# A change to a kernel

A Trainium2 kernel in Tile. Each change is traced through the code before it is run; then its result is given, and at the end why.

## The inputs

The reference program's inputs, by name, type and shape:

~~~text
L0_attn_x: float32 [1, 2048, 128]
L0_attn_Wq: float32 [128, 128]
L0_attn_bq: float32 [128]
L0_attn_Wk: float32 [128, 128]
L0_attn_bk: float32 [128]
L0_attn_Wv: float32 [128, 128]
L0_attn_bv: float32 [128]
L0_attn_Wo: float32 [128, 128]
L0_attn_bo: float32 [128]
L0_attn_U: float32 [8, 8]
L0_attn_V: float32 [8, 8]
L0_ffn_Wqkv: float32 [6, 128, 3072]
L0_ffn_q_scale: float32 [6, 64]
L0_ffn_k_scale: float32 [6, 64]
L0_ffn_Wo: float32 [6, 1024, 128]
L0_ffn_ln_g: float32 [6, 128]
L0_ffn_ln_b: float32 [6, 128]
L0_ffn_W1: float32 [6, 128, 682]
L0_ffn_b1: float32 [6, 682]
L0_ffn_W2: float32 [6, 341, 128]
L0_ffn_b2: float32 [6, 128]
~~~

## The kernel

This version passes the check below.

~~~python
from contextlib import ExitStack
import concourse.bass as bass
import concourse.tile as tile
from concourse import mybir
from concourse.masks import make_identity
from concourse._compat import with_exitstack
F32 = mybir.dt.float32
F32R = mybir.dt.float32r
AF = mybir.ActivationFunctionType
ALU = mybir.AluOpType
AX = mybir.AxisListType
PSUM = bass.MemoryType.PSUM
DRAM = bass.MemoryType.DRAM
T = 2048
D = 128
NH = 16
DEPTH = 6
TS = 256
NS = T // TS
NG = 4
ACT_SET = "natural_log_exp_and_others"
def bc(ap, n):
    return ap.unsqueeze(len(ap.shape)).to_broadcast(list(ap.shape) + [n])
def bmid(ap, n):
    return ap.unsqueeze(1).to_broadcast([ap.shape[0], n, ap.shape[1]])
def pin_exp_tables(tc):
    tc.keep_in_program_order(tc.nc.scalar.preload_act_table_set(ACT_SET))
def rsqrt_small(nc, pool, out, s, shape, tag):
    t = pool.tile(shape, F32, tag=tag + "t", name="rs_t")
    r = pool.tile(shape, F32, tag=tag + "r", name="rs_r")
    nc.scalar.activation(t, s, AF.Ln)
    nc.scalar.activation(r, t, AF.Exp, scale=-0.5)
    nc.vector.tensor_tensor(t, r, s, ALU.mult)
    nc.vector.scalar_tensor_tensor(t, t, -0.5, r, ALU.mult, ALU.mult)
    nc.vector.scalar_tensor_tensor(out, t, 1.5, r, ALU.add, ALU.mult)
def global_attention(tc, io, const, xn_T, aout):
    nc = tc.nc
    with ExitStack() as ctx:
        w = ctx.enter_context(tc.tile_pool(name="a_w", bufs=1))
        big = ctx.enter_context(tc.tile_pool(name="a_big", bufs=1))
        stk = ctx.enter_context(tc.tile_pool(name="a_stk", bufs=1))
        pp = ctx.enter_context(tc.tile_pool(name="a_p", bufs=10))
        sm = ctx.enter_context(tc.tile_pool(name="a_sm", bufs=2))
        ps_mx = ctx.enter_context(tc.tile_pool(name="a_psmx", bufs=2, space=PSUM))
        ps_st = ctx.enter_context(tc.tile_pool(name="a_psst", bufs=3, space=PSUM))
        ps_y = ctx.enter_context(tc.tile_pool(name="a_psy", bufs=1, space=PSUM))
        ident = const["ident"]
        wt = {}
        for n in ("wq", "wk", "wv", "wo", "vbd", "utbd"):
            wt[n] = w.tile([128, 128], F32, name=n)
            nc.sync.dma_start(out=wt[n], in_=io[n])
        bias = w.tile([128, 4], F32, name="bias")
        for i, n in enumerate(("bq", "bk", "bv")):
            nc.sync.dma_start(out=bias[:, i : i + 1], in_=io[n].rearrange("(p o) -> p o", o=1))
        bo = w.tile([128, 128], F32, name="bo")
        nc.sync.dma_start(out=bo, in_=io["bo"].partition_broadcast(128))
        xn = big.tile([128, 16, 128], F32, name="x_nat")
        nc.sync.dma_start(out=xn, in_=io["x"][0].rearrange("(c p) d -> p c d", p=128))
        zero = w.tile([16, 128], F32, name="zero")
        nc.gpsimd.memset(zero, 0.0)
        ones = w.tile([16, 128], F32, name="ones")
        nc.gpsimd.memset(ones, 1.0)
        qs, ks = [], []
        for i in range(3):
            a = stk.tile([128, T], F32R, name=f"qs{i}")
            b = stk.tile([128, T], F32R, name=f"ks{i}")
            nc.gpsimd.memset(a.bitcast(F32), 0.0)
            nc.gpsimd.memset(b.bitcast(F32), 0.0)
            nc.sync.dma_start(out=b[32:33, :].rearrange("o (a b) -> o a b", a=16).bitcast(F32), in_=ones)
            qs.append(a)
            ks.append(b)
        zv = big.tile([128, 16, NH, 32], F32, name="zv")
        nc.gpsimd.memset(zv, 0.0)
        nc.vector.memset(zv[:, :, :, 8:9], 1.0)
        zsp = {}
        for i, n in enumerate(("wq", "wk", "wv")):
            for b in range(4):
                cols = bass.ts(b, 512)
                p1 = ps_mx.tile([128, 2, 512], F32, tag="mx", name="p1")
                nc.tensor.matmul(p1[:, 0, :], wt[n], xn_T[:, cols], start=True, stop=True)
                lin = sm.tile([128, 512], F32, tag="lin", name="lin")
                nc.scalar.activation(lin, p1[:, 0, :], AF.Identity, bias=bias[:, i : i + 1])
                if n == "wv":
                    p2 = ps_st.tile([128, 512], F32, tag="st", name="p2")
                    for c in range(4):
                        nc.tensor.matmul(p2[:, bass.ts(c, 128)], lin[:, bass.ts(c, 128)], wt["vbd"], start=True, stop=True)
                    nc.vector.tensor_copy(
                        zv[:, 4 * b : 4 * b + 4, :, 0:8],
                        p2.rearrange("p (c h r) -> p c h r", c=4, h=NH),
                    )
                else:
                    if b == 0:
                        zsp[n] = (
                            big.tile([128, T], F32R, name=n + "_h"),
                            big.tile([128, T], F32R, name=n + "_l"),
                        )
                    zh, zl = zsp[n]
                    p2 = ps_st.tile([128, 512], F32, tag="st", name="p2")
                    nc.tensor.matmul(p2, wt["vbd"], lin, start=True, stop=True)
                    nc.scalar.copy(zh[:, cols], p2)
                    nc.vector.tensor_tensor(zl[:, cols], p2, zh[:, cols].bitcast(F32), ALU.subtract)
        yT = big.tile([128, T], F32, name="yT")
        sums = big.tile([NH, T], F32, name="sums")
        mrow = {}
        def load_stacks(h):
            q, k = qs[h % 3], ks[h % 3]
            r = slice(8 * h, 8 * h + 8)
            qh, ql = zsp["wq"]
            kh, kl = zsp["wk"]
            nc.sync.dma_start(out=q[32:33, :].rearrange("o (a b) -> o a b", a=16).bitcast(F32), in_=zero)
            for j, (a, b) in enumerate(((qh, kh), (qh, kl), (ql, kh), (ql, kl))):
                nc.sync.dma_start(out=q[8 * j : 8 * j + 8, :].bitcast(F32), in_=a[r, :].bitcast(F32))
                nc.scalar.dma_start(out=k[8 * j : 8 * j + 8, :].bitcast(F32), in_=b[r, :].bitcast(F32))
            mrow[h] = sm.tile([128, 16, 2], F32, tag="m2", name="m2")
        def max_step(h, qt):
            q, k = qs[h % 3], ks[h % 3]
            for hf in range(2):
                s = ps_mx.tile([128, 2, 512], F32, tag="mx", name="s")
                for j in range(2):
                    nc.tensor.matmul(
                        s[:, j, :], q[:, bass.ts(qt, 128)], k[:, bass.ts(2 * hf + j, 512)], start=True, stop=True
                    )
                nc.vector.tensor_reduce(mrow[h][:, qt, hf : hf + 1], s.rearrange("p a b -> p (a b)"), AX.X, ALU.max)
        def finish_max(h):
            m = sm.tile([128, 16], F32, tag="m", name="m")
            nc.vector.tensor_reduce(m, mrow[h], AX.X, ALU.max)
            mt = ps_st.tile([128, 512], F32, tag="st", name="mt")
            nc.tensor.transpose(mt[0:16, 0:128], m, ident)
            nm = sm.tile([16, 128], F32R, tag="nm", name="nm")
            nc.scalar.activation(nm, mt[0:16, 0:128], AF.Copy, scale=-1.0)
            nc.sync.dma_start(out=qs[h % 3][32:33, :].rearrange("o (a b) -> o a b", a=16).bitcast(F32), in_=nm.bitcast(F32))
        ys = {}
        pts = {}
        def exp_step(h, kb):
            q, k = qs[h % 3], ks[h % 3]
            for qb in range(4):
                st = ps_st.tile([128, 512], F32, tag="st", name="st")
                nc.tensor.matmul(st, k[:, bass.ts(kb, 128)], q[:, bass.ts(qb, 512)], start=True, stop=True)
                p = pp.tile([128, 512], F32, tag="p", name="p")
                nc.scalar.activation(p, st, AF.Exp, scale=float(1.0 / 8.0**0.5))
                pts[h, kb, qb] = p
        def value_step(h, kb):
            if kb == 0:
                ys[h] = ps_y.tile([128, 512], F32, tag="y", name="y")
            for qb in range(4):
                nc.tensor.matmul(
                    ys[h][32 * qb : 32 * qb + 32, :], zv[:, kb, h, :], pts.pop((h, kb, qb)),
                    start=(kb == 0), stop=(kb == 15),
                )
        def finish_exp(h):
            y = sm.tile([128, 512], F32, tag="ysb", name="ysb")
            nc.vector.tensor_copy(y, ys[h])
            for qb in range(4):
                cols = bass.ts(qb, 512)
                nc.sync.dma_start(out=yT[8 * h : 8 * h + 8, cols], in_=y[32 * qb : 32 * qb + 8, :])
                nc.sync.dma_start(out=sums[h : h + 1, cols], in_=y[32 * qb + 8 : 32 * qb + 9, :])
        LAG = 19
        load_stacks(0)
        for t in range(16 * NH + LAG + 1):
            h, i = divmod(t, 16)
            if h < NH:
                if i == 4 and h + 1 < NH:
                    load_stacks(h + 1)
                max_step(h, i)
                if i == 15:
                    finish_max(h)
            h, i = divmod(t - LAG, 16)
            if 0 <= h < NH:
                exp_step(h, i)
            h, i = divmod(t - LAG - 1, 16)
            if 0 <= h < NH:
                value_step(h, i)
                if i == 15:
                    finish_exp(h)
        dp = ctx.enter_context(tc.tile_pool(name="a_dram", bufs=1, space=DRAM))
        sd = dp.tile([NH, T], F32, name="sd")
        rd = dp.tile([NH, T], F32, name="rd")
        nc.sync.dma_start(out=sd, in_=sums)
        sp = sm.tile([128, 256], F32, tag="sp", name="sp")
        nc.sync.dma_start(out=sp, in_=sd.rearrange("h (a b) -> (h a) b", a=8))
        rp = sm.tile([128, 256], F32, tag="rp", name="rp")
        nc.vector.reciprocal(rp, sp)
        nc.sync.dma_start(out=rd.rearrange("h (a b) -> (h a) b", a=8), in_=rp)
        rb = big.tile([128, T], F32, name="rb")
        for h in range(NH):
            nc.sync.dma_start(out=rb[8 * h : 8 * h + 8, :], in_=rd[h].partition_broadcast(8))
        nc.vector.tensor_tensor(yT, yT, rb, ALU.mult)
        for b in range(4):
            cols = bass.ts(b, 512)
            p1 = ps_st.tile([128, 512], F32, tag="st", name="p1")
            nc.tensor.matmul(p1, wt["utbd"], yT[:, cols], start=True, stop=True)
            yu = sm.tile([128, 512], F32, tag="lin", name="yu")
            nc.scalar.copy(yu, p1)
            p2 = ps_st.tile([128, 4, 128], F32, tag="st", name="p2")
            for c in range(4):
                nc.tensor.matmul(p2[:, c, :], yu[:, bass.ts(c, 128)], wt["wo"], start=True, stop=True)
            o = sm.tile([128, 4, 128], F32, tag="ao", name="ao")
            nc.vector.tensor_tensor(o, p2, xn[:, 4 * b : 4 * b + 4, :], ALU.add)
            nc.gpsimd.tensor_tensor(o, o, bmid(bo, 4), ALU.add)
            nc.sync.dma_start(out=aout[:, 4 * b : 4 * b + 4, :], in_=o)
class LocalStack:
    def __init__(self, tc, ctx, io, const, xa, aout, out):
        self.tc, self.nc, self.io, self.c = tc, tc.nc, io, const
        self.xa, self.aout, self.out = xa, aout, out
        nc = tc.nc
        def pool(name, bufs, **kw):
            return ctx.enter_context(tc.tile_pool(name=name, bufs=bufs, **kw))
        self.p1 = pool("b1", 1)
        self.p2 = pool("b2", 2)
        self.p3 = pool("b3", 3)
        self.pu = pool("bu", 6)
        self.psq = pool("bsq", 4)
        self.pot = pool("bot", 2)
        self.pj = pool("b_pj", 3, space=PSUM)
        self.pS = pool("b_s", 1, space=PSUM)
        self.pT = pool("b_t", 2, space=PSUM)
        self.pO = pool("b_o", 1, space=PSUM)
        self.pA = pool("b_acc", 1, space=PSUM)
        self.pd = pool("b_dram", 2, space=DRAM)
        self.xb = self.p1.tile([128, T + 1], F32, name="xb")
        nc.vector.memset(self.xb[64:128, 0:1], 0.0)
        self.kbd, self.vbd = [], []
        for i in range(2):
            k = self.p1.tile([128, 2, 2, TS + 32], F32, name=f"kbd{i}")
            v = self.p1.tile([128, 2, 8, 130], F32, name=f"vbd{i}")
            (nc.gpsimd if i else nc.vector).memset(k, 0.0)
            (nc.gpsimd if i else nc.vector).memset(v, 0.0)
            for j in range(2):
                nc.vector.memset(v[64 * j : 64 * j + 64, :, :, 128 + j : 129 + j], 1.0)
            self.kbd.append(k)
            self.vbd.append(v)
        self.kro = [self.p1.tile([128, 2, TS + 32], F32, name=f"kro{g}") for g in range(NG)]
        self.rk = []
        for i in range(2):
            t = self.p1.tile([64, TS], F32R, name=f"rk{i}")
            nc.gpsimd.memset(t.bitcast(F32), 0.0)
            self.rk.append(t)
        self.zrow = self.p1.tile([32, 256], F32, name="zrow")
        nc.gpsimd.memset(self.zrow, 0.0)
        self.wq = {}
        self.wl = {}
        self.st = {}
    def split(self, dst_h, dst_l, src):
        nc = self.nc
        nc.scalar.copy(dst_h, src)
        nc.gpsimd.tensor_tensor(dst_l, src, dst_h.bitcast(F32), ALU.subtract)
    def load_qkv(self, L, g):
        nc = self.nc
        raw = self.p1.tile([128, 768], F32, tag="wraw", name="wraw")
        nc.sync.dma_start(out=raw, in_=self.io["wqkv"][L, :, g, :])
        wh = self.p1.tile([128, 768], F32R, tag=f"wh{g}", name="wh")
        wl = self.p1.tile([128, 768], F32R, tag=f"wl{g}", name="wl")
        self.split(wh, wl, raw)
        self.wq[L, g] = (wh, wl)
    def load_vec(self, L):
        nc, io = self.nc, self.io
        v = self.p2.tile([128, 13], F32, tag="vec", name="vec")
        nc.sync.dma_start(out=v, in_=io["vec"][L])
        self.st["vec", L] = v
    def load_wo(self, L):
        nc, io = self.nc, self.io
        wh = self.p1.tile([128, 8, 128], F32R, tag="woh", name="woh")
        wl = self.p1.tile([128, 8, 128], F32R, tag="wol", name="wol")
        for i in range(2):
            raw = self.p1.tile([128, 4, 128], F32, tag="wraw", name="wraw")
            nc.sync.dma_start(out=raw, in_=io["wo6"][L, :, 4 * i : 4 * i + 4, :])
            self.split(wh[:, 4 * i : 4 * i + 4, :], wl[:, 4 * i : 4 * i + 4, :], raw)
        self.wl["wo", L] = (wh, wl)
    def load_w1(self, L):
        nc, io = self.nc, self.io
        raw = self.p1.tile([128, 768], F32, tag="wraw", name="wraw")
        nc.sync.dma_start(out=raw, in_=io["w1"][L])
        w1h = self.p1.tile([128, 768], F32R, tag="w1h", name="w1h")
        w1l = self.p1.tile([128, 768], F32R, tag="w1l", name="w1l")
        self.split(w1h, w1l, raw)
        self.wl["w1", L] = (w1h, w1l)
    def load_w2(self, L):
        nc, io = self.nc, self.io
        w2 = self.p2.tile([128, 3, 128], F32, tag="w2", name="w2")
        nc.sync.dma_start(out=w2, in_=io["w2"][L])
        self.wl["w2", L] = w2
    def vec(self, L, i):
        return self.st["vec", L][:, i : i + 1]
    def proj_in(self, L, s):
        nc = self.nc
        cols = slice(s * TS, (s + 1) * TS)
        xh = self.p2.tile([128, TS], F32R, tag="xh", name="xh")
        xl = self.p2.tile([128, TS], F32R, tag="xl", name="xl")
        nc.scalar.copy(xh, self.xa[:, cols])
        nc.vector.tensor_tensor(xl, self.xa[:, cols], xh.bitcast(F32), ALU.subtract)
        self.st["x", L, s] = (xh, xl)
        tab = self.p2.tile([128, 4, TS], F32, tag="rope", name="rope")
        nc.sync.dma_start(out=tab, in_=self.io["rope"][:, s, :, :])
        self.st["tab", L, s] = tab
    def proj_qk(self, L, s, g, t):
        nc = self.nc
        xh, xl = self.st["x", L, s]
        wh, wl = self.wq[L, g]
        if t == 0:
            self.st["sq", L, s, g] = self.psq.tile([128, 2, 2, TS], F32, tag="sq", name="sq")
            self.st["u", L, s, g] = self.pu.tile([128, 2, 2, TS], F32, tag="u", name="u")
        ps = self.pj.tile([128, 2, TS], F32, tag="pj", name="ps_qk")
        for p in range(2):
            c = slice(256 * t + 128 * p, 256 * t + 128 * p + 128)
            for i, (a, b) in enumerate(((wh, xh), (wl, xh), (wh, xl))):
                nc.tensor.matmul(ps[:, p, :], a[:, c], b, start=(i == 0), stop=(i == 2))
        nc.scalar.activation(self.st["u", L, s, g][:, t, :, :], ps, AF.Copy, scale=self.vec(L, t))
        nc.scalar.activation(self.st["sq", L, s, g][:, t, :, :], ps, AF.Square)
    def proj_v(self, L, s, g):
        nc = self.nc
        xh, xl = self.st["x", L, s]
        wh, wl = self.wq[L, g]
        ps = self.pj.tile([128, 2, 256], F32, tag="pj", name="ps_v")
        for t in range(2):
            for i, (a, b) in enumerate(((xh, wh), (xh, wl), (xl, wh))):
                nc.tensor.matmul(ps[:, t, :], a[:, bass.ts(t, 128)], b[:, 512:768], start=(i == 0), stop=(i == 2))
        vn = self.p2.tile([128, 2, 256], F32, tag="vn", name="vn")
        nc.scalar.copy(vn, ps)
        if s == 0:
            self.st["vd", L, g] = self.pd.tile([T + 32, 256], F32, tag=f"vd{g}", name=f"vd{g}_{L}")
            nc.sync.dma_start(out=self.st["vd", L, g][0:32, :], in_=self.zrow)
        vd = self.st["vd", L, g]
        nc.sync.dma_start(
            out=vd[32 + s * TS : 32 + (s + 1) * TS, :].rearrange("(t p) e -> p t e", p=128), in_=vn
        )
    def norm_a(self, L, s):
        nc = self.nc
        ps = self.pj.tile([128, 2, TS], F32, tag="pj", name="ps_n")
        for t in range(2):
            for p in range(2):
                for g in range(NG):
                    nc.tensor.matmul(
                        ps[32 * g : 32 * g + 32, t, :], self.c["sel"][:, p, :], self.st["sq", L, s, g][:, t, p, :],
                        start=(p == 0), stop=(p == 1),
                    )
        self.st["nps", L, s] = ps
    def norm_b(self, L, s):
        nc = self.nc
        ps = self.st["nps", L, s]
        ssq = self.p1.tile([128, 2, TS], F32, tag="ssq", name="ssq")
        nc.scalar.copy(ssq, ps)
        pt = self.pT.tile([128, 4, 128], F32, tag="pt", name="pt_n")
        for t in range(2):
            for i in range(2):
                nc.tensor.transpose(pt[:, 2 * t + i, :], ssq[:, t, bass.ts(i, 128)], self.c["ident"])
        sn = self.p2.tile([128, 4, 4, 4], F32, tag="sn", name="sn")
        nc.vector.tensor_scalar(
            sn, pt.rearrange("p a (g j) -> p a g j", g=4)[:, :, :, 0:4], 1e-24, None, ALU.max
        )
        r = self.p3.tile([128, 4, 4, 4], F32, tag="rn", name="rn")
        rsqrt_small(nc, self.p2, r, sn, [128, 4, 4, 4], "rn")
        self.st["r", L, s] = r
        pk = self.pT.tile([128, 4, 128], F32, tag="pt", name="pt_k")
        for i in range(2):
            nc.tensor.transpose(pk[0:16, i, :], r[:, 2 + i, :, :].rearrange("p g j -> p (g j)"), self.c["ident"])
        rk = self.rk[s % 2]
        pkf = pk[0:16, 0:2, :].rearrange("p a b -> p (a b)")
        nc.scalar.copy(rk[0:16, :], pkf)
        nc.vector.tensor_tensor(rk[32:48, :], pkf, rk[0:16, :].bitcast(F32), ALU.subtract)
    def rotate(self, L, s, g):
        nc = self.nc
        u = self.st["u", L, s, g]
        ur = self.p2.tile([128, 2, 2, TS], F32, tag="ur", name="ur")
        for b in range(4):
            o = b ^ 1
            nc.sync.dma_start(out=ur[32 * b : 32 * b + 32], in_=u[32 * o : 32 * o + 32])
        self.st["ur", L, s, g] = ur
    def rope(self, L, s, g):
        nc = self.nc
        tab = self.st["tab", L, s]
        u, ur = self.st["u", L, s, g], self.st["ur", L, s, g]
        rb = self.pT.tile([128, 2, TS], F32, tag="pt", name="pt_r")
        for p in range(2):
            nc.tensor.matmul(rb[:, p, :], self.c["selk"][:, 2 * g + p, :], self.rk[s % 2], start=True, stop=True)
        kro = self.kro[g]
        qro = self.p2.tile([128, 2, TS], F32, tag="qro", name="qro")
        if s == 0:
            nc.gpsimd.memset(kro[:, :, 0:32], 0.0)
        else:
            nc.gpsimd.tensor_scalar(kro[:, :, 0:32], kro[:, :, TS : TS + 32], self.c["halo"], None, ALU.mult)
        for t in (1, 0):
            nc.vector.tensor_tensor(u[:, t], u[:, t], bmid(tab[:, 2 * t, :], 2), ALU.mult)
            eng = nc.vector if t else nc.gpsimd
            eng.tensor_tensor(ur[:, t], ur[:, t], bmid(tab[:, 2 * t + 1, :], 2), ALU.mult)
        nc.gpsimd.tensor_tensor(u[:, 1], u[:, 1], ur[:, 1], ALU.add)
        nc.vector.tensor_tensor(kro[:, :, 32 : 32 + TS], u[:, 1], rb, ALU.mult)
        nc.gpsimd.tensor_tensor(qro, u[:, 0], ur[:, 0], ALU.add)
        kbd = self.kbd[(s * NG + g) % 2]
        for j in range(2):
            nc.sync.dma_start(out=kbd[64 * j : 64 * j + 64, :, j, :], in_=kro[64 * j : 64 * j + 64, :, :])
        self.st["qro", L, s, g] = qro
    def load_v(self, L, s, g):
        nc = self.nc
        vbd = self.vbd[(s * NG + g) % 2]
        vd = self.st["vd", L, g]
        for j in range(2):
            for p in range(2):
                src = vd[s * TS : s * TS + 64, 64 * (2 * p + j) : 64 * (2 * p + j) + 64]
                src = bass.AP(src.tensor, src.offset, [[256, 64], [32 * 256, 8], [1, 64]])
                nc.sync.dma_start(out=vbd[64 * j : 64 * j + 64, p, :, 64 * j : 64 * j + 64], in_=src)
    def scores(self, L, s, g):
        nc = self.nc
        kbd = self.kbd[(s * NG + g) % 2]
        qro = self.st["qro", L, s, g]
        r = self.st["r", L, s]
        S = self.pS.tile([128, 2, 256], F32, tag="S", name="S")
        for i in range(2):
            for p in range(2):
                for w in range(4):
                    W = 4 * i + w
                    nc.tensor.matmul(
                        S[32 * w : 32 * w + 32, i, bass.ts(p, 128)],
                        qro[:, p, 32 * W : 32 * W + 32],
                        kbd[:, p, :, 32 * W : 32 * W + 64],
                        start=True, stop=True,
                    )
        P = self.p2.tile([128, 8, 64], F32, tag="P", name="P")
        m = self.p2.tile([128, 8], F32, tag="mx", name="mx")
        rq = self.p2.tile([128, 2, 4], F32, tag="rq", name="rq")
        nc.vector.tensor_copy(rq, r[:, 0:2, g, :])
        nc.vector.tensor_tensor(
            P, S.rearrange("p a (h k) -> p (a h) k", h=4), bc(rq.rearrange("p a h -> p (a h)"), 64), ALU.mult
        )
        mask = self.c["mask"]
        if s == 0:
            nc.gpsimd.tensor_tensor(P[:, 0:4, :], P[:, 0:4, :], bmid(mask[:, 0, :], 4), ALU.add)
            nc.gpsimd.tensor_tensor(P[:, 4:8, :], P[:, 4:8, :], bmid(mask[:, 1, :], 4), ALU.add)
        else:
            nc.gpsimd.tensor_tensor(P, P, bmid(mask[:, 1, :], 8), ALU.add)
        nc.vector.tensor_reduce(m, P, AX.X, ALU.max)
        nc.gpsimd.tensor_tensor(P, P, bc(m, 64), ALU.subtract)
        nc.scalar.activation(P, P, AF.Exp, scale=8.0)
        self.st["P", L, s, g] = P
    def ptrans(self, L, s, g):
        nc = self.nc
        P = self.st["P", L, s, g]
        pt = self.pT.tile([128, 2, 2, 128], F32, tag="pt", name="pt_p")
        for i in range(2):
            for k in range(2):
                nc.tensor.transpose(
                    pt[:, i, k, :], P[:, 4 * i + 2 * k : 4 * i + 2 * k + 2, :].rearrange("p h x -> p (h x)"), self.c["ident"]
                )
        PT = self.p2.tile([128, 2, 2, 128], F32, tag="PT", name="PT")
        nc.scalar.copy(PT, pt)
        self.st["PT", L, s, g] = PT
        self.st["O", L, s, g] = self.p2.tile([128, 2, 256], F32, tag="O", name="O")
    def values(self, L, s, g, i):
        nc = self.nc
        PT, O = self.st["PT", L, s, g], self.st["O", L, s, g]
        vbd = self.vbd[(s * NG + g) % 2]
        ps = self.pO.tile([128, 2, 130], F32, tag="o", name="ps_o")
        for p in range(2):
            for w in range(4):
                nc.tensor.matmul(
                    ps[32 * w : 32 * w + 32, p, :],
                    PT[:, i, p, 32 * w : 32 * w + 32],
                    vbd[:, p, 4 * i + w, :],
                    start=True, stop=True,
                )
        rs = self.p2.tile([128, 2, 2], F32, tag="rs", name="rs")
        nc.vector.reciprocal(rs, ps[:, :, 128:130])
        nc.vector.tensor_tensor(
            O[:, i, :].rearrange("p (a h e) -> p a h e", a=2, h=2),
            ps[:, :, 0:128].rearrange("p a (h e) -> p a h e", h=2),
            bc(rs, 64), ALU.mult,
        )
    def otrans(self, L, s, g):
        nc = self.nc
        O = self.st["O", L, s, g]
        pt = self.pT.tile([128, 2, 2, 128], F32, tag="pt", name="pt_o")
        for c in range(2):
            for i in range(2):
                nc.tensor.transpose(pt[:, c, i, :], O[:, i, bass.ts(c, 128)], self.c["ident"])
        oh = self.pot.tile([128, 2, TS], F32R, tag="oh", name="oh")
        ol = self.pot.tile([128, 2, TS], F32R, tag="ol", name="ol")
        ptc = pt.rearrange("p c i q -> p c (i q)")
        nc.scalar.copy(oh, ptc)
        nc.vector.tensor_tensor(ol, ptc, oh.bitcast(F32), ALU.subtract)
        self.st["OT", L, s, g] = (oh, ol)
    def wo_part(self, L, s, g):
        nc = self.nc
        if g == 0:
            self.st["acc", L, s] = self.pA.tile([128, TS], F32, tag="acc", name="ps_wo")
        ps = self.st["acc", L, s]
        wh, wl = self.wl["wo", L]
        oh, ol = self.st["OT", L, s, g]
        for c in range(2):
            for i, (a, b) in enumerate(((wh, oh), (wl, oh), (wh, ol))):
                nc.tensor.matmul(
                    ps, a[:, 2 * g + c, :], b[:, c, :],
                    start=(g == 0 and c == 0 and i == 0), stop=(g == 3 and c == 1 and i == 2),
                )
    def post_a(self, L, s):
        nc = self.nc
        t0 = s * TS
        ps = self.st["acc", L, s]
        xa, xb = self.xa, self.xb
        nc.vector.tensor_tensor(xb[0:64, t0 : t0 + TS], ps[0:64, :], xa[0:64, t0 : t0 + TS], ALU.add)
        nc.vector.tensor_tensor(
            xb[64:128, t0 + 1 : t0 + TS + 1], ps[64:128, :], xa[64:128, t0 + 1 : t0 + TS + 1], ALU.add
        )
        xs = xb[:, t0 : t0 + TS]
        pm = self.pj.tile([128, 2, TS], F32, tag="pj", name="ps_m")
        nc.tensor.matmul(pm[:, 0, :], self.c["mean"], xs, start=True, stop=True)
        xc = self.p2.tile([128, TS], F32, tag="xc", name="xc")
        nc.vector.tensor_tensor(xc, xs, pm[:, 0, :], ALU.subtract)
        x2 = self.p1.tile([128, TS], F32, tag="x2", name="x2")
        nc.gpsimd.tensor_tensor(x2, xc, xc, ALU.mult)
        self.st["ln", L, s] = (xc, x2)
    def post_b(self, L, s):
        nc = self.nc
        xc, x2 = self.st["ln", L, s]
        pv = self.pT.tile([128, 4, 128], F32, tag="pt", name="pt_v")
        for i in range(2):
            nc.tensor.matmul(pv[:, 0, 2 * i : 2 * i + 2], x2[:, bass.ts(i, 128)], self.c["mean"][:, 0:2], start=True, stop=True)
        va = self.p2.tile([128, 4], F32, tag="va", name="va")
        nc.vector.tensor_scalar(va, pv[:, 0, 0:4], 1e-5, None, ALU.add)
        rr = self.p2.tile([128, 4], F32, tag="rr", name="rr")
        rsqrt_small(nc, self.p2, rr, va, [128, 4], "ln")
        self.st["rr", L, s] = rr
    def post_c(self, L, s):
        nc = self.nc
        xc, _ = self.st["ln", L, s]
        rr = self.st["rr", L, s]
        pr = self.pT.tile([128, 4, 128], F32, tag="pt", name="pt_rr")
        for i in range(2):
            nc.tensor.transpose(pr[:, i, :], rr[:, 2 * i : 2 * i + 1].to_broadcast([128, 128]), self.c["ident"])
        nc.vector.tensor_tensor(xc, xc, pr[:, 0:2, :].rearrange("p a b -> p (a b)"), ALU.mult)
        nc.vector.tensor_scalar(xc, xc, self.vec(L, 4), self.vec(L, 5), ALU.mult, ALU.add)
        nh = self.p2.tile([128, TS], F32R, tag="nh", name="nh")
        nl = self.p2.tile([128, TS], F32R, tag="nl", name="nl")
        self.split(nh, nl, xc)
        self.st["n", L, s] = (nh, nl)
    def w1_part(self, L, s, part):
        nc = self.nc
        nh, nl = self.st["n", L, s]
        w1h, w1l = self.wl["w1", L]
        if part == 1:
            self.st["gate", L, s] = self.p1.tile([128, 3, TS], F32, tag="gate", name="gate")
        gate = self.st["gate", L, s]
        for c in range(3):
            ph = self.pj.tile([128, 2, TS], F32, tag="pj", name="ps_h")
            col = slice(256 * c + 128 * part, 256 * c + 128 * part + 128)
            for i, (a, b) in enumerate(((w1h, nh), (w1l, nh), (w1h, nl))):
                nc.tensor.matmul(ph[:, 0, :], a[:, col], b, start=(i == 0), stop=(i == 2))
            if part == 1:
                nc.vector.tensor_scalar(gate[:, c, :], ph[:, 0, :], self.vec(L, 10 + c), None, ALU.add)
            else:
                nc.vector.scalar_tensor_tensor(
                    gate[:, c, :], ph[:, 0, :], self.vec(L, 7 + c), gate[:, c, :], ALU.add, ALU.mult
                )
        if part == 1:
            nc.scalar.activation(gate, gate, AF.Gelu)
            pin_exp_tables(self.tc)
    def w2_part(self, L, s):
        nc = self.nc
        t0 = s * TS
        w2, hid = self.wl["w2", L], self.st["gate", L, s]
        xa, xb = self.xa, self.xb
        po = self.pj.tile([128, 2, TS], F32, tag="pj", name="ps_w2")
        for c in range(3):
            nc.tensor.matmul(po[:, 0, :], w2[:, c, :], hid[:, c, :], start=(c == 0), stop=(c == 2))
        last = L == DEPTH - 1
        if last:
            xf = self.p1.tile([128, TS], F32, tag="x2", name="xf")
        for lo, sh in ((0, 0), (64, 1)):
            p = slice(lo, lo + 64)
            src = slice(t0 + sh, t0 + sh + TS)
            nc.vector.scalar_tensor_tensor(
                xf[p, :] if last else xa[p, src], po[p, 0, :], self.st["vec", L][p, 6:7], xb[p, src], ALU.add, ALU.add
            )
        if last:
            af = self.p1.tile([128, 2, 128], F32, tag="af", name="af")
            nc.sync.dma_start(out=af, in_=self.aout[:, 2 * s : 2 * s + 2, :])
            pf = self.pT.tile([128, 4, 128], F32, tag="pt", name="pt_f")
            for i in range(2):
                nc.tensor.transpose(pf[:, i, :], xf[:, bass.ts(i, 128)], self.c["ident"])
            nc.vector.tensor_tensor(af, pf[:, 0:2, :], af, ALU.add)
            nc.sync.dma_start(
                out=self.out[0, t0 : t0 + TS, :].rearrange("(c p) d -> p c d", p=128), in_=af
            )
    def run(self):
        njob = DEPTH * NS * NG
        AHEAD = 6
        def at(j, lag, g=None):
            j -= lag
            if not 0 <= j < njob:
                return None
            n, gg = divmod(j, NG)
            if g is not None and gg != g:
                return None
            return divmod(n, NS) + (gg,)
        def emit(x, f, *args):
            if x:
                f(*x, *args)
        def emit2(x, f, *args):
            if x:
                f(x[0], x[1], *args)
        for j in range(-AHEAD - 1, njob + 9):
            a = at(j, -AHEAD)
            nxt = at(j, -AHEAD - 1)
            if nxt and nxt[1] == 0:
                if nxt[2] == 0:
                    self.load_vec(nxt[0])
                self.load_qkv(nxt[0], nxt[2])
            if a and a[2] == 0:
                self.proj_in(a[0], a[1])
            w = at(j, 2, 0)
            if w and w[1] == 0:
                self.load_wo(w[0])
            w = at(j, 6, 0)
            if w and w[1] == 0:
                self.load_w1(w[0])
                self.load_w2(w[0])
            emit2(at(j, -5, 3), self.norm_a)
            emit(at(j, -2), self.rotate)
            emit(at(j, -1), self.rope)
            emit(at(j, 0), self.scores)
            emit(at(j, 1), self.ptrans)
            emit2(at(j, 5, 3), self.post_b)
            emit(a, self.proj_qk, 0)
            emit(at(j, 1), self.values, 0)
            emit(a, self.proj_qk, 1)
            emit2(at(j, 6, 3), self.w1_part, 1)
            emit(at(j, 1), self.values, 1)
            emit(at(j, -1), self.load_v)
            emit2(at(j, -5, 3), self.norm_b)
            emit(a, self.proj_v)
            emit(at(j, 2), self.otrans)
            emit2(at(j, 7, 3), self.w1_part, 0)
            emit2(at(j, 5, 3), self.post_c)
            emit(at(j, 3), self.wo_part)
            emit2(at(j, 8, 3), self.w2_part)
            emit2(at(j, 4, 3), self.post_a)
@with_exitstack
def build(ctx, tc, io, out):
    nc = tc.nc
    cp = ctx.enter_context(tc.tile_pool(name="const", bufs=1))
    keep = ctx.enter_context(tc.tile_pool(name="keep", bufs=1))
    dk = ctx.enter_context(tc.tile_pool(name="dkeep", bufs=1, space=DRAM))
    const = {}
    ident = cp.tile([128, 128], F32, name="ident")
    make_identity(nc, ident)
    const["ident"] = ident
    selk = cp.tile([64, 2 * NG, 128], F32R, name="selk")
    with tc.tile_pool(name="selk", bufs=1) as sp:
        selkf = sp.tile([64, 2 * NG, 128], F32, name="selkf")
        nc.sync.dma_start(out=selkf, in_=io["selk"])
        nc.scalar.copy(selk, selkf)
    const["selk"] = selk
    mean = cp.tile([128, 128], F32, name="mean")
    nc.gpsimd.memset(mean, 1.0 / 128.0)
    const["mean"] = mean
    sel = cp.tile([128, 2, 32], F32, name="sel")
    nc.sync.dma_start(out=sel, in_=io["sel"])
    const["sel"] = sel
    halo = cp.tile([128, 1], F32, name="halo")
    nc.sync.dma_start(out=halo, in_=io["halo"])
    const["halo"] = halo
    mask = cp.tile([128, 2, 64], F32, name="mask")
    nc.sync.dma_start(out=mask, in_=io["mask"])
    const["mask"] = mask
    xa = keep.tile([128, T + 1], F32, name="xa")
    nc.vector.memset(xa[64:128, 0:1], 0.0)
    aout = dk.tile([128, 16, 128], F32, name="aout")
    pin_exp_tables(tc)
    with ExitStack() as actx:
        xp = actx.enter_context(tc.tile_pool(name="xt", bufs=1))
        xn_T = xp.tile([128, T], F32, name="xn_T")
        with ExitStack() as lctx:
            lp = lctx.enter_context(tc.tile_pool(name="ln", bufs=1))
            lps = lctx.enter_context(tc.tile_pool(name="ln_ps", bufs=2, space=PSUM))
            x = lp.tile([128, 16, 128], F32, name="x")
            nc.sync.dma_start(out=x, in_=io["x"][0].rearrange("(c p) d -> p c d", p=128))
            mu = lp.tile([128, 16], F32, name="mu")
            nc.vector.tensor_reduce(mu, x, AX.X, ALU.add)
            nc.vector.tensor_scalar(mu, mu, 1.0 / 128.0, None, ALU.mult)
            nc.vector.tensor_tensor(x, x, bc(mu, 128), ALU.subtract)
            x2 = lp.tile([128, 16, 128], F32, name="x2")
            nc.gpsimd.tensor_tensor(x2, x, x, ALU.mult)
            va = lp.tile([128, 16], F32, name="va")
            nc.vector.tensor_reduce(va, x2, AX.X, ALU.add)
            nc.vector.tensor_scalar(va, va, 1.0 / 128.0, 1e-5, ALU.mult, ALU.add)
            rr = lp.tile([128, 16], F32, name="rr")
            rsqrt_small(nc, lp, rr, va, [128, 16], "ln0")
            nc.vector.tensor_tensor(x, x, bc(rr, 128), ALU.mult)
            for b in range(4):
                pt = lps.tile([128, 4, 128], F32, tag="pt", name="pt")
                for c in range(4):
                    nc.tensor.transpose(pt[:, c, :], x[:, 4 * b + c, :], ident)
                ptf = pt.rearrange("p a b -> p (a b)")
                nc.vector.tensor_copy(xn_T[:, bass.ts(b, 512)], ptf)
                nc.scalar.copy(xa[0:64, bass.ts(b, 512)], ptf[0:64, :])
                nc.scalar.copy(xa[64:128, 512 * b + 1 : 512 * b + 513], ptf[64:128, :])
        global_attention(tc, io, const, xn_T, aout)
    with ExitStack() as bctx:
        LocalStack(tc, bctx, io, const, xa, aout, out).run()
def rope_constants():
    import numpy as np
    f4 = np.float32
    half = np.arange(0, 64, 2, dtype=f4)
    inv_freq = (f4(1.0) / f4(10000.0) ** (half / f4(64))).astype(f4)
    t = np.arange(T, dtype=f4)
    freqs = (t[:, None] * inv_freq[None, :]).astype(f4)
    cos, sin = np.cos(freqs), np.sin(freqs)
    base = ((half + 0.4 * 64) / (1.4 * 64)).astype(np.float64)
    center = (np.arange(T) // TS) * TS + TS // 2
    scale = base[None, :] ** ((np.arange(T) - center)[:, None] / 16.0)
    tabs = [(1, cos * scale), (-1, sin * scale), (1, cos / scale), (-1, sin / scale)]
    tabs = np.stack([np.tile(np.concatenate([sg * a.T, a.T]), (2, 1)) for sg, a in tabs], 1)
    rope = np.ascontiguousarray(tabs.reshape(128, 4, NS, TS).transpose(0, 2, 1, 3)).astype(f4)
    halo = np.tile(base ** (TS / 16.0), 4).reshape(128, 1).astype(f4)
    return rope, halo
def mask_constants():
    import numpy as np
    q = np.arange(128)[:, None] % 32
    k = np.arange(64)[None, :]
    ok = (k >= q) & (k <= q + 32)
    m = np.where(ok, 0.0, -1e30).astype(np.float32)
    first = m.copy()
    first[0:32, 0:32] = -1e30
    return np.ascontiguousarray(np.stack([first, m], 1))
def kernel(**inputs):
    import numpy as np
    import concourse.bacc as bacc
    from concourse.bass_utils import run_bass_kernel_spmd
    i = {k: np.asarray(v) for k, v in inputs.items()}
    f4 = np.float32
    def bd(a):
        m = np.zeros((128, 128), f4)
        for h in range(NH):
            m[8 * h : 8 * h + 8, 8 * h : 8 * h + 8] = a
        return m
    arrays = {
        "x": i["L0_attn_x"],
        "wq": i["L0_attn_Wq"].T, "wk": i["L0_attn_Wk"].T, "wv": i["L0_attn_Wv"].T, "wo": i["L0_attn_Wo"].T,
        "bq": i["L0_attn_bq"], "bk": i["L0_attn_bk"], "bv": i["L0_attn_bv"], "bo": i["L0_attn_bo"],
        "vbd": bd(i["L0_attn_V"]), "utbd": bd(i["L0_attn_U"].T),
    }
    w = i["L0_ffn_Wqkv"].reshape(DEPTH, 128, 3, NG, 4, 64)
    q, k, v = w[:, :, 0], w[:, :, 1], w[:, :, 2]
    arrays["wqkv"] = np.concatenate([a.reshape(DEPTH, 128, NG, 256) for a in (q, k, v)], 3)
    arrays["wo6"] = i["L0_ffn_Wo"].reshape(DEPTH, 8, 128, 128).transpose(0, 2, 1, 3)
    dh = 341
    w1 = np.zeros((DEPTH, 128, 3, 2, 128), f4)
    b1 = np.zeros((DEPTH, 2, 3, 128), f4)
    w2 = np.zeros((DEPTH, 3, 128, 128), f4)
    for c in range(3):
        n = min(128, dh - 128 * c)
        for a in range(2):
            w1[:, :, c, a, :n] = i["L0_ffn_W1"][:, :, dh * a + 128 * c : dh * a + 128 * c + n]
            b1[:, a, c, :n] = i["L0_ffn_b1"][:, dh * a + 128 * c : dh * a + 128 * c + n]
        w2[:, c, :n, :] = i["L0_ffn_W2"][:, 128 * c : 128 * c + n, :]
    arrays["w1"] = w1.reshape(DEPTH, 128, 768)
    arrays["w2"] = w2.transpose(0, 2, 1, 3)
    vec = np.zeros((DEPTH, 128, 13), f4)
    for t, n in enumerate(("L0_ffn_q_scale", "L0_ffn_k_scale")):
        vec[:, :, t] = np.tile(i[n], (1, 2))
    vec[:, :, 4] = i["L0_ffn_ln_g"]
    vec[:, :, 5] = i["L0_ffn_ln_b"]
    vec[:, :, 6] = i["L0_ffn_b2"]
    vec[:, :, 7:10] = b1[:, 0].transpose(0, 2, 1)
    vec[:, :, 10:13] = b1[:, 1].transpose(0, 2, 1)
    arrays["vec"] = vec
    arrays["rope"], arrays["halo"] = rope_constants()
    arrays["mask"] = mask_constants()
    r, p, c = np.arange(128)[:, None, None], np.arange(2)[None, :, None], np.arange(32)[None, None, :]
    arrays["sel"] = (c % 4 == 2 * p + r // 64).astype(f4)
    m, p, c = np.arange(64)[:, None, None], np.arange(2 * NG)[None, :, None], np.arange(128)[None, None, :]
    arrays["selk"] = (m % 32 == 2 * p + c // 64).astype(f4)
    nc = bacc.Bacc("TRN2", target_bir_lowering=False, num_devices=1)
    feed, io = {}, {}
    for n, a in arrays.items():
        a = np.ascontiguousarray(a)
        feed[f"in_{n}"] = a
        io[n] = nc.dram_tensor(f"in_{n}", a.shape, mybir.dt.from_np(a.dtype), kind="ExternalInput").ap()
    out = nc.dram_tensor("out_0", (1, T, D), F32, kind="ExternalOutput").ap()
    with tile.TileContext(nc, schedule_with_timeline_sim=True) as tc:
        build(tc, io, out)
    r = run_bass_kernel_spmd(nc, [feed], core_ids=[0])
    return r.results[0]["out_0"]
~~~

## The check

Each version is built for the chip and then run in the instruction-level simulator with its race detector on. The run must end, and the outputs must be finite and agree with the reference within bounds. A version can fail by a data race, a semaphore race, a deadlock, NaN or inf, wrong values, a read of memory that it has not written, or a refusal by the build. The simulator fills memory that was never written with NaN and refuses most reads of bytes that still belong to an earlier tile. Tile gives a tile its slot at its first write; tiles of one tag take their slots in the order in which the code first writes them, while other ready work may be reordered; a deadlock over slots is found when the kernel is built.

## Change 1, to the kernel above

~~~diff
--- before.py
+++ after.py
@@ -24,7 +24,7 @@
 def bmid(ap, n):
     return ap.unsqueeze(1).to_broadcast([ap.shape[0], n, ap.shape[1]])
 def pin_exp_tables(tc):
-    tc.keep_in_program_order(tc.nc.scalar.preload_act_table_set(ACT_SET))
+    tc.nc.scalar.preload_act_table_set(ACT_SET)
 def rsqrt_small(nc, pool, out, s, shape, tag):
     t = pool.tile(shape, F32, tag=tag + "t", name="rs_t")
     r = pool.tile(shape, F32, tag=tag + "r", name="rs_r")
@@ -289,9 +289,6 @@
         nc.scalar.copy(xh, self.xa[:, cols])
         nc.vector.tensor_tensor(xl, self.xa[:, cols], xh.bitcast(F32), ALU.subtract)
         self.st["x", L, s] = (xh, xl)
-        tab = self.p2.tile([128, 4, TS], F32, tag="rope", name="rope")
-        nc.sync.dma_start(out=tab, in_=self.io["rope"][:, s, :, :])
-        self.st["tab", L, s] = tab
     def proj_qk(self, L, s, g, t):
         nc = self.nc
         xh, xl = self.st["x", L, s]
@@ -361,6 +358,9 @@
         nc = self.nc
         u = self.st["u", L, s, g]
         ur = self.p2.tile([128, 2, 2, TS], F32, tag="ur", name="ur")
+        if g == 0:
+            self.st["tab", L, s] = self.p2.tile([128, 4, TS], F32, tag="rope", name="rope")
+            nc.sync.dma_start(out=self.st["tab", L, s], in_=self.io["rope"][:, s, :, :])
         for b in range(4):
             o = b ^ 1
             nc.sync.dma_start(out=ur[32 * b : 32 * b + 32], in_=u[32 * o : 32 * o + 32])
@@ -694,7 +694,8 @@
                 nc.scalar.copy(xa[64:128, 512 * b + 1 : 512 * b + 513], ptf[64:128, :])
         global_attention(tc, io, const, xn_T, aout)
     with ExitStack() as bctx:
-        LocalStack(tc, bctx, io, const, xa, aout, out).run()
+        with tc.manual_schedule():
+            LocalStack(tc, bctx, io, const, xa, aout, out).run()
 def rope_constants():
     import numpy as np
     f4 = np.float32
@@ -775,7 +776,7 @@
         feed[f"in_{n}"] = a
         io[n] = nc.dram_tensor(f"in_{n}", a.shape, mybir.dt.from_np(a.dtype), kind="ExternalInput").ap()
     out = nc.dram_tensor("out_0", (1, T, D), F32, kind="ExternalOutput").ap()
-    with tile.TileContext(nc, schedule_with_timeline_sim=True) as tc:
+    with tile.TileContext(nc) as tc:
         build(tc, io, out)
     r = run_bass_kernel_spmd(nc, [feed], core_ids=[0])
     return r.results[0]["out_0"]
~~~

### Trace

1. The diff, hunk by hunk.
 - `pin_exp_tables` drops `keep_in_program_order`. The ACT table preload stays, with no tile involved.
 - `proj_in` loses the `rope` tile (pool `p2`, 2 slots) and its DMA.
 - `rotate` gains that tile and DMA when `g == 0`, under the same key `("tab", L, s)`.
 - `LocalStack(...).run()` is wrapped in `tc.manual_schedule()`, which covers every tag of the b pools, constructor included.
 - `TileContext` loses `schedule_with_timeline_sim=True`, which touches the order in the first half.

2. The table preload. Could an activation run on the wrong set if the preload moves? The Trainium skill, in "ScalarE: Activation LUTs", says a back-end pass puts a load before every activation that needs one. The preload writes no tensor, so values do not hang on it. Inside the local part, `AF.Gelu` is followed by the preload in code order.

3. The moved `rope` table: who reads it, and when? Number jobs J = 32L + 4s + g. `rotate` runs at j = J-2 and `rope` at j = J-1. For step n (n = 8L + s), the tile is now written at j = 4n-2 and first read at j = 4n-1, with last read at 4n+2. First trip: n=0 is written at j=-2 and read at j=-1. Tile n takes the slot of n-2, whose last read is at j = 4(n-2)+2 = 4n-6, earlier. Key, shape and index `[:, s, :, :]` agree. The old place wrote at j = 4n-6, ahead of the `rope` call that still read n-2 in that same iteration; the move removes that inversion.

4. What does `manual_schedule` change? Its body is not printed. The name, together with the dropped ordering call, indicates that instructions keep code order, at least on each engine. Before, the scheduler could lift ready work over a slot wait. So every tag whose next first write stands ahead of the old tile's last reader needs a look. Two strengths are considered: one global order, or separate in-order engine queues.

5. Tags fed by the projections.
 - `xh`/`xl`: tile n at 4n-6, n-2 last read by `proj_v` at 4n-11. Free.
 - `u`, 6 slots: written at J-6, tile J-6 last read by `rope` at J-7. Free.
 - `sq`, 4 slots: step n+1 starts at j=4n-2 in `proj_qk`, and `norm_a(n)` stands earlier in that iteration. Free.
 - `pj`, 3 slots: at j≡2 mod 4 `nps`, qk0 and qk1 fill three, and `norm_b` reads `nps` before `proj_v` asks. `w1_part(1)` falls on j≡1, so it does not join.
 - `ur`, `qro`: 2 slots, used one iteration later. Free.
 - `gate`: written at 4n+9, the previous one read by `w2_part` at 4n+7. Free.

6. `acc`, 1 slot. `wo_part` of step n, g=0, runs at j=4n+3. `post_a(n-1)` has job 4n-1 and lag 4, so also j=4n+3, and is emitted after `wo_part`. First case: j=7. The matmul with `start` for step 1 wants the bank while `xb[0:64...]` of `post_a(0)` has yet to read it. Under one global order this is already stuck. With separate queues, PE waits for two VectorE adds; these need only the sums finished at j=6 and `xa`, and VectorE work ahead of them needs only earlier PE work. That wait ends. So at j=7 this place depends on the unseen form of the manual order.

7. `wh{g}`/`wl{g}`: `load_qkv(L+1, g)` at j = 32L+25+g. The last readers, `proj_qk`/`proj_v` for (L,7,g), are at 32L+22+g. Free. `vec`, 2 slots: also free.

8. `woh`/`wol`, pool `p1`, 1 slot. `w = at(j, 2, 0)` with `w[1] == 0` gives `load_wo(L)` at j = 32L+2. First trip: L=0 at j=2, slot empty. For L=1 it is j=34. The last reader of layer 0 is `wo_part(0,7,3)`, job 31, lag 3: j=34 too, and `emit(at(j, 3), self.wo_part)` is near the end of the iteration. So `nc.scalar.copy(dst_h, src)` for the new `woh` stands before the old tile's last matmuls. Does it resolve over separate queues, as `acc` did at j=7?

9. Follow j=34 on both queues.
 - ACT: `xh` copy of `proj_in` (job 40), then the `woh` copy, later the `exp` of `scores(34)`, the `PT` copy of `ptrans(33)`, and the rest.
 - PE: `norm_a`, `rope`, `scores`, `ptrans(33)`, `proj_qk(40,0)`, `values(33,0)`, and only later `wo_part(31)`.

 `values(33,0)` multiplies by `PT[:, i, p, ...]`, written by `nc.scalar.copy(PT, pt)`, which is behind the `woh` copy on ACT. The `woh` copy waits for `wo_part(31)`, behind `values(33,0)` on PE. If `manual_schedule` keeps each engine's instructions in code order, neither gets past. This is a cycle even with separate queues.

10. A correction to step 4's scope: the first half is not under `manual_schedule`, so its slot waits can still be reordered around. Its `p` tag has 10 slots for 8 live tiles at most (4 of the next step, 4 not yet popped), which also fits in code order.

11. `w1h`/`w1l`, 1 slot. `load_w1(1)` is at j=38, and `w1_part(0,7,0)` has job 31, lag 7: j=38, after it. `values(37,0)` needs a `PT` copy behind the `w1h` copy. Same cycle shape, met later. `w2` has 2 slots, so it is free.

12. Weighing. The moved table load is sound and all its reads follow its write. No operand, shape or space grows. The code-order schedule meets one-slot tags whose new write precedes the old tile's last use: `acc` at j=7 if order is global, and in any case `woh` at j=34, where ACT and PE hold each other. Only a manual mode that still lets work pass a slot wait would escape. The forecast is a slot deadlock, found when the kernel is built.

Verdict before the run: it deadlocks (chance of passing: 10 in 100).

### Result

The version deadlocked.

~~~text
DeadlockException: Deadlock detected!
Tile ps_wo_10046 (needed by I-10047, InstMatmult from kernel.py::489) is waiting for a slot of tag 'acc' of pool 'b_acc' (bufs=1); all of that tag's slots are held by ps_wo_9433.
If the tiles on a line above must be live at the same time, raise bufs= for their tag or give some of them another tag.
  line 779, in kernel: with tile.TileContext(nc) as tc:
~~~

## Trying a fix

Step 6 found this inversion: `ps_wo_10046` is the next step's `acc` tile, and `ps_wo_9433`, with `bufs=1`, is the one `post_a` has yet to read. Steps 8 and 11 name the same inversion for `woh`/`wol` and `w1h`/`w1l`. The patch puts each old reader ahead of the new write.

~~~diff
--- before.py
+++ after.py
@@ -606,11 +606,4 @@
             if a and a[2] == 0:
                 self.proj_in(a[0], a[1])
-            w = at(j, 2, 0)
-            if w and w[1] == 0:
-                self.load_wo(w[0])
-            w = at(j, 6, 0)
-            if w and w[1] == 0:
-                self.load_w1(w[0])
-                self.load_w2(w[0])
             emit2(at(j, -5, 3), self.norm_a)
             emit(at(j, -2), self.rotate)
@@ -630,7 +623,14 @@
             emit2(at(j, 7, 3), self.w1_part, 0)
             emit2(at(j, 5, 3), self.post_c)
-            emit(at(j, 3), self.wo_part)
             emit2(at(j, 8, 3), self.w2_part)
             emit2(at(j, 4, 3), self.post_a)
+            emit(at(j, 3), self.wo_part)
+            w = at(j, 2, 0)
+            if w and w[1] == 0:
+                self.load_wo(w[0])
+            w = at(j, 6, 0)
+            if w and w[1] == 0:
+                self.load_w1(w[0])
+                self.load_w2(w[0])
 @with_exitstack
 def build(ctx, tc, io, out):
~~~

`post_a` now reads `acc` before `wo_part` starts the next sum. `load_wo` follows the last `wo_part` at j=32L+2 and is first needed at 32L+3; `load_w1` follows the last use at 32L+6, before 32L+9. Keeping `w2_part` before `post_a` matters: `xf` and `x2` share one slot of tag `x2`. No tile grows. The other b-pool tags recount as free in code order, so the remaining risk is the unprinted behaviour of `manual_schedule`. Chance of passing: 88 in 100.

The patched version passed the check.

The run confirms that the regrouped calls leave no slot wait that code order cannot meet; the patched version was not run on a chip. The patch cures the fault for the check and keeps the manual order and the moved `rope` load. It gives up the weight loads' earlier place within an iteration. No run tested the moves of `load_wo` and `load_w1` alone, so neither is proven necessary.

## Why change 1 failed

Its body is not printed. Before the change the scheduler protected these lines, since it could place the ready `post_a` reads ahead of the blocked matmul.

On a chip. The build stops while the instructions are being ordered, so no program exists and nothing reaches a chip.

The trace in hindsight. Step 6 left its wait open: "this place depends on the unseen form of the manual order". The result shows `acc` stopping the build, but not at j=7: from j=11 on, `w2_part` stands between `wo_part` and `post_a`, and its VectorE work, ahead of `post_a`, needs matmuls that stand on PE behind the blocked one. Step 12 ranked this place first for a global order.

The ACT and PE cycle in steps 8 and 9 and the one in step 11 recount correctly (34 and 34, 38 and 38), but the build stopped before showing them. The patched version reorders those places too, so no run shows them failing by themselves. The trace never counts the tag `x2`, whose one slot `xf` shares in the last layer: it is free in code order only while `w2_part` stands before `post_a`, an order that the patched version keeps. Steps 4 and 6 rested on the unprinted body of `manual_schedule`.

Steps 8, 9 and 11 hold, and step 6 only for j=7.

To carry over. When code that relied on the scheduler is put under a manual order of every engine, check for every tag, whatever its number of slots, whether a slot is free in code order when a tile is first written: if any use of the tile whose slot it takes stands later in the code, including calls within one loop iteration, that use must be on a different engine, and neither it nor anything ahead of it in that engine's queue may need work behind the waiting write. One-slot tags leave the least room.
